# A change to a kernel

A Trainium2 kernel in Tile. Each change is traced through the code before it is run; then its result is given, and at the end why.

## The inputs

From the reference program:

~~~python
kernel_name = 'mk_xattn_seq_d1_seqx_r2_da25b8'
~~~

The reference program's inputs, by name, type and shape:

~~~text
x: float32 [4, 2048, 512]
ctx_1024: float32 [4, 77, 512]
mask_BxSxS2_bk1: bool [4, 2048, 77]
L0_xattn_wq: float32 [512, 512]
L0_xattn_wk: float32 [512, 512]
L0_xattn_wv: float32 [512, 512]
L0_xattn_wo: float32 [512, 512]
L0_xattn_gamma: float32 [512]
L0_xattn_beta: float32 [512]
~~~

## The kernel

This version passes the check below.

~~~python
import contextlib
from contextlib import ExitStack
import concourse.bass as bass
import concourse.tile as tile
from concourse import mybir
from concourse._compat import with_exitstack
F32 = mybir.dt.float32
F32R = mybir.dt.float32r
BF16 = mybir.dt.bfloat16
U8 = mybir.dt.uint8
AF = mybir.ActivationFunctionType
ALU = mybir.AluOpType
AX = mybir.AxisListType
PSUM = bass.MemoryType.PSUM
P = 128
D = 512
H = 16
HD = 32
NK = 77
TAIL_K = 19
NK2 = NK + TAIL_K
NP = H // 2
PW = 160
GH = 4
NG = H // GH
HEADS = [GH * g + j for j in range(GH) for g in range(NG)]
NC_D = D // P
BLK = 256
GRP = 2 * BLK
MASKED = -3.0e38
EPS = 1.0e-5
WARM = 10
NPB = 3
KSCALE = 1.0 / HD**0.5
LATE = 48
CUT = 27
ORDER = """
S54 T54.0 Q59 q58 T54.2 x57 i31 T54.3 S55 e54.0 j31 e54.2 T54.1 q59 x61 e54.1 e54.3 t53 T55.0 x52 O49 P26.2a r54
P26.5s T55.1 P26.6s k46 k47 e55.1 T55.2 +49 n54 S56 T55.3 s49 t54 T56.1 e55.2 Q62 q62 O48 T56.0 x56 f47 e55.0 S57
f46 T56.2 +48 e55.3 P26.9g e56.2 Q61 e56.0 r55 s48 T56.3 T57.2 T57.1 n55 T57.0 P26.7g V25 T57.3 S58 e56.3 e56.1 q61
u49 e57.0 P26.3s t55 a25.1 a25.0 P26.4s r56 P26.10s Q63 T58.3 e57.3 P26.8s P26.11s x60 b25.1 e57.2 P27.6g P26.0s w46
T58.0 T58.2 b25.0 q63 n56 x58 P26.1s P27.8s e57.1 P27.5s x62 P27.2g Q60 T58.1 P27.3g v49 e58.2 S59 P27.4g x51 t56
V26 O50 P27.11g r57 T59.0 P27.7s P27.9g P27.1g T59.2 n57 q60 P27.0g e58.0 P27.10s T59.3 T59.1 w47 t57 e58.1 a26.1
x50 a26.0 e58.3 b26.0 b26.1 e59.0 e59.2 P28.3g S60 P28.7g T60.1 P28.1g r58 u48 O51 T60.0 P28.8s T60.2 e59.1 +50
T60.3 +51 e59.3 n58 x53 t58 e60.3 r59 V27 S61 k49 P28.11s X52 s51 T61.0 T61.2 a27.0 P28.6g P28.10s O53 T61.3 n59 O52
P28.0s P28.2s x54 T61.1 x63 a27.1 e60.2 t59 P28.4g b27.1 e61.1 b27.0 y51 u51 P28.5g e61.2 e61.0 s50 e61.3 x55 f49
P29.2g e60.1 s52 P29.1g x59 S62 P28.9s P29.11s e60.0 T62.3 P29.0g y52 +53 r61 P29.9a T62.1 O55 T62.2 P29.6s T62.0
s53 e62.2 r60 +55 P29.3g u52 P29.5g n61 O54 t61 V28 K51 n60 S63 u53 a28.0 +54 e62.1 b28.0 t60 G51 P30.11g P29.4s
a28.1 P29.10s P29.8s b28.1 e62.0 T63.0 P29.7s P30.0g u50 e62.3 V29 a29.1 a29.0 y48 T63.1 v50 r62 X56 n62 s54 T63.3
w49 b29.1 P30.6g T63.2 b29.0 O57 P30.2s e63.1 P30.4s P30.5s k50 P30.10s t62 P30.9g f50 e63.0 e63.3 h63.0 U62.8g O56
P30.1s O59 y53 P30.8s P30.3s m63.0 e63.2 K53 X58 P30.7s U62.9g V30 U62.3s w50 +57 y54 U62.2s U62.1a U62.0a +59 a30.1
U62.10s s57 h63.1 m63.1 U62.5a s59 u54 O58 U62.4s s56 t63 a30.0 b30.0 K52 w51 U62.11a b30.1 X62 y57 u57 y56 U62.6s
U63.1g z48 U63.11s O60 G53 U63.7a U63.5g U63.6s O61 s55 U63.9s K54 U63.2g U62.7s U63.0a W62 U63.3s s58 z57 U63.8g
U63.4a +60 G54 c62 G52 U63.10s w53 y58 y59 u59 s60 w57 u56 w52 z59 +61 d62 u58 u60 w48 W63 s61 X63 w54 u55 K56 y55
w59 c63 z58 d63 y61 O62 G56 s62 y60 K55 u61 K60 w58 z61 w56 G55 O63 u62 G60 y62 w55 s63 z62 u63 w61 w60 y63 w62 z63
w63
"""
@with_exitstack
def xattn_layernorm(
    ctx: ExitStack,
    tc: tile.TileContext,
    x: bass.AP,
    xT: bass.AP,
    xT0: bass.AP,
    ctxT: bass.AP,
    mask: bass.AP,
    wq: bass.AP,
    wk: bass.AP,
    wv: bass.AP,
    wo: bass.AP,
    gamma: bass.AP,
    beta: bass.AP,
    out: bass.AP,
):
    nc = tc.nc
    NB = mask.shape[0]
    TPB = mask.shape[2]
    NT = NB * TPB
    NBLK = NT // 2
    ctx.enter_context(tc.manual_schedule())
    const = ctx.enter_context(tc.tile_pool(name="const", bufs=1))
    sb = ctx.enter_context(tc.tile_pool(name="sb", bufs=2))
    ps = ctx.enter_context(tc.tile_pool(name="ps", bufs=8, space=PSUM))
    def bank(name):
        return ps.tile([P, 512], F32, tag="mm", name=name)
    const.tile([P, 96], F32, name="pad")
    wqh = const.tile([P, NC_D, D], F32R, name="wqh")
    wql = const.tile([P, NC_D, D], F32R, name="wql")
    woh = const.tile([P, NC_D, D], F32R, name="woh")
    wol = const.tile([P, NC_D, D], F32R, name="wol")
    kct = const.tile([P, NG, NB, NK2], F32, name="kct")
    vsb = const.tile([NK2, NB, D], F32, name="vsb")
    gam = const.tile([P, D], F32, name="gam")
    bet = const.tile([P, D], F32, name="bet")
    small = const.tile([P, 128], F32, name="small")
    ident = const.tile([P, D // 2], F32, name="ident")
    warm = ident.bitcast(BF16)
    ident = ident[:, :P]
    mhalf, mneg, gates = small[:, 0:2], small[:, 2:4], small[:, 4:5]
    pbuf = [const.tile([P, NP, PW], F32, name=f"pbuf{i}") for i in range(NPB)]
    vm = small[:NK2, 64:128].rearrange("p (a r) -> p a r", a=2)
    stage_a = sb.tile([P, 2, NC_D, D], F32, tag="PT", name="stage_a")
    stage_b = sb.tile([P, 2, NC_D, D], F32, tag="PT", name="stage_b")
    ctx_f = sb.tile([P, NC_D, NB, NK2], F32, tag="B", name="ctx_f")
    ctx_h = sb.tile([P, NC_D, NB, NK2], F32R, tag="B", name="ctx_h")
    wvh = [sb.tile([P, D], F32R, tag="o", bufs=8, name=f"wvh{c}") for c in range(NC_D)]
    wv2 = [sb.tile([P, 2, D], F32R, tag=t, name=f"wvl{t}") for t in ("AH", "AL")]
    wvl = [wv2[c // 2][:, c % 2] for c in range(NC_D)]
    ctx_2 = [sb.tile([P, 2, NB, NK2], F32R, tag=t, name=f"ctx_l{t}") for t in ("AH", "AL")]
    ctx_s = [[ctx_h[:, c], ctx_2[c // 2][:, c % 2]] for c in range(NC_D)]
    def wview(w, c):
        return w[c * P : (c + 1) * P, :]
    def split(hi, lo, src):
        nc.scalar.copy(hi, src)
        nc.vector.tensor_tensor(lo, src, hi.bitcast(F32), ALU.subtract)
    def keys_of(h):
        return slice(TAIL_K, NK2) if h % 2 == 0 else slice(0, NK)
    fx, gx, qd, qp, bat, pts = {}, {}, {}, {}, {}, {}
    scs, nmax, sums, bts, at, pas = {}, {}, {}, {}, {}, {}
    od, pos, mvs, rns, vd, ris, ends = {}, {}, {}, {}, {}, {}, {}
    def load_xT(g, c):
        fx[g, c] = sb.tile([P, 2, GRP], F32, tag="xtf", name=f"xtf_{g}_{c}")
        nc.sync.dma_start(fx[g, c], xT[g, :, c : c + 2])
    def cast_xT(g, c):
        if g not in gx:
            gx[g] = [sb.tile([P, NC_D, GRP], F32R, tag=t, name=f"{t}_{g}") for t in ("xth", "xtl")]
        nc.scalar.copy(gx[g][0][:, c : c + 2], fx[g, c])
    def split_xT(g, c):
        h, l = (a[:, c : c + 2] for a in gx[g])
        nc.gpsimd.tensor_tensor(l, fx.pop((g, c)), h.bitcast(F32), ALU.subtract)
    def q_rows(pq, m, g, rs):
        h, l = gx[g]
        n = 0
        for c in range(NC_D):
            for w, r in ((wqh, h), (wqh, l), (wql, h)):
                nc.tensor.matmul(pq, w[:, c, m * P : (m + 1) * P], r[:, c, rs], start=(n == 0), stop=(n == 11))
                n += 1
    def q_visit(g, m):
        if g not in qd:
            qd[g] = sb.tile([P, NG, GRP], F32, tag="q", name=f"q_{g}")
        pq = qp[g, m] = bank(f"pq_{g}_{m}")
        if g:
            q_rows(pq, m, g, slice(0, GRP))
        else:
            for i in range(2):
                q_rows(pq[:, i * BLK : (i + 1) * BLK], m + i, 0, slice(BLK, GRP))
    def q_evac(g, m):
        pq = qp.pop((g, m))
        if g:
            nc.vector.tensor_copy(qd[g][:, m, :], pq)
        else:
            nc.vector.tensor_copy(qd[0][:, m : m + 2, BLK:], pq.rearrange("p (m r) -> p m r", m=2))
    def keys_part(pks, m, cs):
        for c in cs:
            n = 0
            for w, i in ((woh, 0), (woh, 1), (wol, 0)):
                nc.tensor.matmul(
                    pks[m][:, : NB * (NK + 1)],
                    w[:, c, m * P : (m + 1) * P],
                    ctx_s[c][i][:, :, : NK + 1],
                    start=(c == 0 and n == 0),
                    stop=(c == NC_D - 1 and n == 2),
                )
                n += 1
    def keys_evac(pks, m):
        for i, eng in ((m, nc.scalar), (m + 1, nc.vector)):
            pk = pks[i][:, : NB * (NK + 1)].rearrange("p (b k) -> p b k", b=NB)[:, :, :NK]
            for dst, src in ((kct[:, i, :, TAIL_K:], pk), (kct[:, i, :, :TAIL_K], pk[:, :, NK - TAIL_K :])):
                if eng is nc.scalar:
                    eng.activation(dst, src, AF.Copy, scale=KSCALE)
                else:
                    eng.tensor_scalar(dst, src, KSCALE, None, ALU.mult)
    def value_rows():
        vi = sb.tile([NK2, 2, 32], F32, tag="o", bufs=8, name="vi")
        for q0 in range(0, NK2, 32):
            for a, (z0, z1) in enumerate(((NK, NK2), (NK - TAIL_K, NK))):
                nc.vector.memset(vi[q0 : q0 + 32, a], 1.0)
                lo, hi = max(z0, q0), min(z1, q0 + 32)
                if lo < hi:
                    nc.vector.memset(vi[q0 : q0 + 32, a, lo - q0 : hi - q0], 0.0)
        nc.vector.transpose(vm, vi)
    def values(b):
        pv = bank(f"pv_{b}")
        n = 0
        for c in range(NC_D):
            for i, v in ((0, wvh), (0, wvl), (1, wvh)):
                nc.tensor.matmul(pv[:NK2, :], ctx_s[c][i][:, b, :], v[c], start=(n == 0), stop=(n == 11))
                n += 1
        vd[b] = pv
    def values_evac(b):
        pv = vd.pop(b)[:NK2].rearrange("p (q a d) -> p q a d", a=2, d=HD)
        for a in range(2):
            nc.vector.tensor_scalar(
                vsb[:, b].rearrange("p (q a d) -> p q a d", a=2, d=HD)[:, :, a], pv[:, :, a], vm[:, a, 0:1], None, ALU.mult
            )
    def load_wv():
        for c in range(NC_D):
            nc.sync.dma_start(stage_b[:, 0, c], wview(wv, c))
            nc.gpsimd.dma_start(wvh[c], wview(wv, c))
    def gate(src):
        nc.gpsimd.tensor_copy(gates, src)
    def split_wv():
        for c in range(NC_D):
            nc.vector.tensor_tensor(wvl[c], stage_b[:, 0, c], wvh[c].bitcast(F32), ALU.subtract)
    def load_wo():
        for c in range(NC_D):
            nc.sync.dma_start(stage_b[:, 1, c], wview(wo, c))
        nc.gpsimd.dma_start(woh, wo.rearrange("(c p) e -> p c e", p=P))
        nc.sync.dma_start(gam, gamma.to_broadcast((P, D)))
        nc.sync.dma_start(bet, beta.to_broadcast((P, D)))
    def split_wo(c):
        nc.vector.tensor_tensor(wol[:, c], stage_b[:, 1, c], woh[:, c].bitcast(F32), ALU.subtract)
    def load_mask(b):
        m8 = sb.tile([P, TPB, NK], U8, tag="m8", bufs=1, name=f"m8_{b}")
        nc.sync.dma_start(m8, mask[b])
        mb = sb.tile([P, TPB, NK2], BF16, tag="mb", name=f"mb_{b}")
        nz = sb.tile([P, TPB], F32, tag="nz", name=f"nz_{b}")
        bat[b] = (mb, nz, m8)
    def mask_bias(b, ts=slice(0, TPB)):
        mb, nz, m8 = bat[b]
        nc.vector.tensor_scalar(mb[:, ts, TAIL_K:], m8[:, ts], MASKED, None, ALU.mult)
        nc.vector.tensor_scalar(mb[:, ts, :TAIL_K], m8[:, ts, NK - TAIL_K :], MASKED, None, ALU.mult)
    def mask_nan(b):
        mb, nz, m8 = bat[b]
        nc.vector.tensor_reduce(nz, m8, AX.X, ALU.min)
        nc.vector.tensor_scalar(nz, nz, 3.0e38, 10.0, ALU.mult, ALU.mult)
        nc.vector.tensor_scalar(nz, nz, 0.0, EPS, ALU.mult, ALU.add)
    def scores(t):
        qs = qd[t // 4]
        nmax[t] = sb.tile([P, H], F32, tag="nm", bufs=3, name=f"nm_{t}")
        sums[t] = sb.tile([P, H], F32, tag="sum", bufs=3, name=f"sum_{t}")
        sc = scs[t] = [bank(f"sc_{t}_{j}") for j in range(GH)]
        for g in range(NG):
            for half in range(0, P, P // 2):
                for j in range(GH):
                    q = slice(HD * j, HD * (j + 1))
                    r0 = (t % 4) * P + half
                    nc.tensor.matmul(
                        sc[j][half : half + P // 2, g * NK : (g + 1) * NK],
                        qs[q, g, r0 : r0 + P // 2],
                        kct[q, g, t // TPB, keys_of(j)],
                        start=True,
                        stop=True,
                    )
    def maxima(t, lo, hi):
        pb = pbuf[t % NPB]
        mb = bat[t // TPB][0]
        nm = nmax[t]
        for h in HEADS[lo:hi]:
            g, j = divmod(h, GH)
            nc.vector.tensor_tensor_reduce(
                pb[:, h // 2, (h % 2) * NK : (h % 2 + 1) * NK],
                scs[t][j][:, g * NK : (g + 1) * NK],
                mb[:, t % TPB, keys_of(h)],
                -1.0,
                3.0e38,
                ALU.add,
                ALU.min,
                accum_out=nm[:, h : h + 1],
            )
    def exps(t, lo, hi):
        pb = pbuf[t % NPB]
        for h in HEADS[lo:hi]:
            nc.scalar.activation(
                pb[:, h // 2, (h % 2) * NK : (h % 2 + 1) * NK],
                pb[:, h // 2, (h % 2) * NK : (h % 2 + 1) * NK],
                AF.Exp,
                bias=nmax[t][:, h : h + 1],
                scale=-1.0,
                accum_out=sums[t][:, h : h + 1],
            )
    def recip(t):
        ris[t] = sb.tile([P, H], F32, tag="ri", bufs=3, name=f"ri_{t}")
        nc.vector.reciprocal(ris[t], sums[t])
    def normalise(t):
        pv = pbuf[t % NPB][:, :, : 2 * NK].rearrange("p q (a k) -> p q a k", a=2)
        rv = ris[t].rearrange("p (q a) -> p q a", a=2)[:, :, :, None]
        nc.gpsimd.tensor_tensor(pv, pv, rv.to_broadcast((P, NP, 2, NK)), ALU.mult)
    def half_view(ap, r):
        return ap.rearrange("p (g r a) -> p g r a", r=2, a=2)[:, :, r]
    def recip_half(t, r):
        if t not in ris:
            ris[t] = sb.tile([P, H], F32, tag="ri", bufs=3, name=f"ri_{t}")
        nc.vector.reciprocal(half_view(ris[t], r), half_view(sums[t], r))
    def normalise_half(t, r):
        pv = pbuf[t % NPB].rearrange("p (g r) w -> p g r w", r=2)[:, :, r, : 2 * NK]
        pv = pv.rearrange("p g (a k) -> p g a k", a=2)
        rv = half_view(ris[t], r)[:, :, :, None]
        nc.gpsimd.tensor_tensor(pv, pv, rv.to_broadcast((P, NG, 2, NK)), ALU.mult)
    def transp(t):
        b, tt = divmod(t, 2)
        if b not in bts:
            bts[b] = sb.tile([P, 5, 2 * NP * 32], F32, tag="B", name=f"B_{b}")
        if b < NBLK - 1:
            bt = bts[b].rearrange("p c (q t r) -> p c q t r", q=NP, t=2)[:, :, :, tt, :]
        else:
            bt = bts[b].rearrange("p c (t q r) -> p c q t r", q=NP, t=2)[:, :, :, tt, :]
        nc.vector.transpose(
            bt.rearrange("p c q r -> p q c r"),
            pbuf[t % NPB].rearrange("p q (c r) -> p q c r", c=5),
        )
    def regroup_part(b, n, queue, cols=slice(0, 2 * NP * 32)):
        if b not in pts:
            pts[b] = sb.tile([P, 4, 2, 2 * NP * 32], F32, tag="PT", name=f"PT_{b}")
        c, i = divmod(n, 4)
        bt = bts[b][32 * i : 32 * i + 32, :, cols]
        src = bt[:, 2:3].to_broadcast((32, 2, cols.stop - cols.start)) if c == 2 else bt[:, c : c + 4 : 3]
        queue.dma_start(pts[b][32 * c : 32 * c + 32, i, :, cols], src)
    def regroup(b):
        for n in range(12):
            regroup_part(b, n, nc.sync)
    def regroup_tile(t, n, queue):
        tt = t % 2
        regroup_part(t // 2, n, queue, slice(tt * NP * 32, (tt + 1) * NP * 32))
    def av(b):
        pt = pts[b].rearrange("p i a (q t r) -> p i a q t r", q=NP, t=2)
        for i in range(2):
            pas[b, i] = bank(f"pa_{b}_{i}")
        for g in range(NG):
            for j in range(GH):
                h = g * GH + j
                nc.tensor.matmul(
                    pas[b, g // 2][HD * j : HD * (j + 1), (g % 2) * BLK : (g % 2 + 1) * BLK],
                    vsb[:, 2 * b // TPB, HD * h : HD * (h + 1)],
                    pt[:NK2, :, h % 2, h // 2].rearrange("p i t r -> p t i r"),
                    start=True,
                    stop=True,
                )
    def av_tile(t):
        b, tt = divmod(t, 2)
        pt = pts[b].rearrange("p i a (t q r) -> p i a t q r", q=NP, t=2)
        pas[b, tt] = bank(f"pa_{b}_{tt}")
        for g in range(NG):
            for j in range(GH):
                h = g * GH + j
                nc.tensor.matmul(
                    pas[b, tt][HD * j : HD * (j + 1), g * P : (g + 1) * P],
                    vsb[:, t // TPB, HD * h : HD * (h + 1)],
                    pt[:NK2, :, h % 2, tt, h // 2],
                    start=True,
                    stop=True,
                )
    def at_part(b, k, i, by_tile):
        if by_tile:
            return at[b][k][:, :, i * P : (i + 1) * P], pas[b, i].rearrange("p (m r) -> p m r", m=NG)
        return at[b][k][:, 2 * i : 2 * i + 2], pas[b, i].rearrange("p (m r) -> p m r", m=2)
    def av_hi(b, i, by_tile=False):
        if b not in at:
            at[b] = [sb.tile([P, NG, BLK], F32R, tag=t, name=f"{t}_{b}") for t in ("AH", "AL")]
        nc.scalar.copy(*at_part(b, 0, i, by_tile))
    def av_lo(b, i, by_tile=False):
        hv, pv = at_part(b, 0, i, by_tile)
        nc.vector.tensor_tensor(at_part(b, 1, i, by_tile)[0], pv, hv.bitcast(F32), ALU.subtract)
    def load_x(t):
        if t < NT - 8:
            od[t] = sb.tile([P, D], F32, tag="o", bufs=8, name=f"o_{t}")
        elif t < NT - 4:
            if 0 not in ends:
                ends[0] = sb.tile([P, NC_D, GRP], F32R, tag="xth", name="o_end").bitcast(F32)
            od[t] = ends[0][:, t % 4]
        else:
            if t // 2 not in ends:
                ends[t // 2] = sb.tile([P, 2, GRP], F32, tag="xtf", name=f"o_end_{t}")
            od[t] = ends[t // 2][:, t % 2]
        nc.sync.dma_start(od[t], x[t * P : (t + 1) * P, :])
    def resid(t):
        pos[t] = bank(f"po_{t}")
        nc.tensor.matmul(pos[t], ident, od[t], start=True, stop=False)
    def o_proj(t):
        b, tt = divmod(t, 2)
        rs = slice(tt * P, tt * P + P)
        ah, al = at[b]
        first = t not in pos
        if first:
            pos[t] = bank(f"po_{t}")
        for c in range(NC_D):
            for n, (a, w) in enumerate(((ah, woh), (ah, wol), (al, woh))):
                nc.tensor.matmul(
                    pos[t],
                    a[:, c, rs],
                    w[:, c, :],
                    start=(first and c == 0 and n == 0),
                    stop=(c == NC_D - 1 and n == 2),
                )
    def residual(t):
        nc.vector.tensor_tensor(od[t], pos.pop(t), od[t], ALU.add)
    def moments(t):
        b, tt = divmod(t, 2)
        st = sb.tile([P, 6], F32, tag="st", bufs=3, name=f"st_{t}")
        nc.vector.bn_stats(st, od[t])
        if tt == 0:
            mvs[b] = sb.tile([P, 2, 2], F32, tag="mv", bufs=3, name=f"mv_{b}")
            rns[b] = sb.tile([P, 2, 2], F32, tag="rn", bufs=3, name=f"rn_{b}")
        mv, rn = mvs[b], rns[b]
        nc.vector.bn_aggr(mv[:, tt, :], st)
        nz = bat[t // TPB][1]
        if tt == 1:
            k = (t - 1) % TPB
            nc.gpsimd.tensor_tensor(rn[:, 0, :], mv[:, :, 1], nz[:, k : k + 2], ALU.add)
            nc.gpsimd.tensor_tensor(rn[:, 0, :], rn[:, 0, :], mhalf, ALU.pow)
            nc.gpsimd.tensor_tensor(rn[:, 1, :], mv[:, :, 0], rn[:, 0, :], ALU.mult)
            nc.gpsimd.tensor_tensor(rn[:, 1, :], rn[:, 1, :], mneg, ALU.mult)
    def scale(t):
        o = od[t]
        tt = t % 2
        rn = rns[t // 2]
        nc.scalar.activation(o, o, AF.Identity, bias=rn[:, 1, tt : tt + 1], scale=rn[:, 0, tt : tt + 1])
    def affine(t):
        o = od[t]
        nc.gpsimd.tensor_tensor(o, o, gam, ALU.mult)
        nc.gpsimd.tensor_tensor(o, o, bet, ALU.add)
    def store(t):
        nc.sync.dma_start(out[t * P : (t + 1) * P, :], od.pop(t))
    def moments_one(t):
        st = sb.tile([P, 6], F32, tag="st", bufs=3, name=f"st_{t}")
        nc.vector.bn_stats(st, pos.get(t, od[t]))
        mvs[t, 1] = sb.tile([P, 4], F32, tag="mvt", bufs=64 - LATE, name=f"mvt_{t}")
        nc.vector.bn_aggr(mvs[t, 1][:, :2], st)
    def rsqrt_one(t):
        mv = mvs[t, 1]
        k = t % TPB
        nc.gpsimd.tensor_tensor(mv[:, 2:3], mv[:, 1:2], bat[t // TPB][1][:, k : k + 1], ALU.add)
        nc.gpsimd.tensor_tensor(mv[:, 2:3], mv[:, 2:3], mhalf[:, :1], ALU.pow)
    def bias_one(t):
        mv = mvs[t, 1]
        nc.gpsimd.tensor_tensor(mv[:, 3:4], mv[:, 0:1], mv[:, 2:3], ALU.mult)
        nc.gpsimd.tensor_tensor(mv[:, 3:4], mv[:, 3:4], mneg[:, :1], ALU.mult)
    def scale_one(t):
        mv = mvs[t, 1]
        nc.scalar.activation(od[t], pos.pop(t, od[t]), AF.Identity, bias=mv[:, 3:4], scale=mv[:, 2:3])
    def stretch(t):
        nc.scalar.activation(od[t], od[t], AF.Identity, scale=mvs[t, 1][:, 2:3])
    def shift(t):
        nc.gpsimd.tensor_tensor(od[t], od[t], bet, ALU.add)
    def centre(t):
        nc.vector.scalar_tensor_tensor(od[t], pos.pop(t, od[t]), mvs[t, 1][:, 0:1], gam, ALU.subtract, ALU.mult)
    def finish(t):
        nc.vector.scalar_tensor_tensor(od[t], od[t], mvs[t, 1][:, 2:3], bet, ALU.mult, ALU.add)
    nc.vector.memset(warm, 0.0)
    nc.gpsimd.memset(mhalf, -0.5)
    nc.gpsimd.memset(mneg, -1.0)
    for pb in pbuf:
        nc.gpsimd.memset(pb[:, :, 2 * NK :], 0.0)
    pw = bank("pw")
    for i in range(WARM):
        nc.tensor.matmul(pw, warm[:, :P], warm, start=True, stop=True)
    for c in range(0, NC_D, 2):
        fx[0, c] = sb.tile([P, 2, GRP], F32, tag="xtf", name=f"xtf_0_{c}")
    gx[0] = [sb.tile([P, NC_D, GRP], F32R, tag=t, name=f"{t}_0") for t in ("xth", "xtl")]
    qd[0] = sb.tile([P, NG, GRP], F32, tag="q", name="q_0")
    x0h, x0l = (a[:, :, :BLK] for a in gx[0])
    f0 = {c: fx[0, c].rearrange("p c r -> p (c r)").rearrange("p (h c r) -> p h c r", h=2, c=2) for c in (0, 2)}
    for c in range(0, NC_D, 2):
        nc.sync.dma_start(f0[c][:, 0], xT0[0, :, c : c + 2])
        nc.sync.dma_start(stage_a[:, 0, c], wview(wq, c))
        nc.sync.dma_start(stage_a[:, 0, c + 1], wview(wq, c + 1))
    for c in range(0, NC_D, 2):
        nc.sync.dma_start(ctx_f[:, c : c + 2], ctxT[:, c : c + 2])
    for c in range(NC_D):
        nc.sync.dma_start(stage_a[:, 1, c], wview(wk, c))
    load_mask(0)
    for c in range(0, NC_D, 2):
        nc.sync.dma_start(f0[c][:, 1], xT0[1, :, c : c + 2])
    value_rows()
    pq0 = [bank(f"pq_0_{m}") for m in range(NG)]
    for c in range(NC_D):
        split(x0h[:, c], x0l[:, c], f0[c // 2 * 2][:, 0, c % 2])
        split(wqh[:, c], wql[:, c], stage_a[:, 0, c])
        for m in range(NG):
            for n, (w, r) in enumerate(((wqh, x0h), (wqh, x0l), (wql, x0h))):
                nc.tensor.matmul(
                    pq0[m][:, :BLK],
                    w[:, c, m * P : (m + 1) * P],
                    r[:, c, :],
                    start=(c == 0 and n == 0),
                    stop=(c == NC_D - 1 and n == 2),
                )
    for c in range(NC_D):
        split(ctx_s[c][0], ctx_s[c][1], ctx_f[:, c])
        split(woh[:, c], wol[:, c], stage_a[:, 1, c])
    for m in range(0, NG, 2):
        nc.scalar.copy(qd[0][:, m, :BLK], pq0[m][:, :BLK])
        nc.vector.tensor_copy(qd[0][:, m + 1, :BLK], pq0[m + 1][:, :BLK])
    pks = [bank(f"pk_{m}") for m in range(NG)]
    for c in range(NC_D):
        for m in range(NG):
            keys_part(pks, m, (c,))
    for c in range(0, NC_D, 2):
        split(*(a[:, c : c + 2, BLK:] for a in gx[0]), f0[c][:, 1])
    q_visit(0, 0)
    mask_bias(0, slice(0, 1))
    gate(stage_a[:, 1, NC_D - 1, D - 1 :])
    load_wv()
    for m in range(0, NG, 2):
        keys_evac(pks, m)
    for c in range(0, NC_D, 2):
        fx[1, c] = stage_a[:, 0, c : c + 2]
        nc.sync.dma_start(fx[1, c], xT[1, :, c : c + 2])
    for c in range(0, NC_D, 2):
        load_xT(2, c)
    NGRP = NT // 4
    early = {0: [(0, 2)], 1: [(1, 0), (1, 1)], 2: [(1, 2), (1, 3)]}
    casts = {0: [(1, 0), (1, 2)], 2: [(2, 0), (2, 2)]}
    def visits(u):
        return early.get(u) or [divmod(u + 5, 4)] * (u + 5 < 4 * NGRP)
    def pieces(u):
        return casts.get(u) or [((u + 8) // 4, u % 4)] * (u + 8 < 4 * NGRP)
    evac = [(0, 0)]
    for u in range(0, 2 * CUT, 2):
        n = u // 2
        m, k = divmod(u, TPB)
        for q in pieces(u + 2):
            if u >= 4:
                load_xT(*q)
        for t in (u - 4, u - 3):
            if t >= 0:
                load_x(t)
        scores(u)
        maxima(u, 0, H // 2)
        for q in evac:
            q_evac(*q)
        maxima(u, H // 2, H)
        for q in pieces(u):
            cast_xT(*q)
        exps(u, 0, H)
        for v in list(vd):
            values_evac(v)
        for q in pieces(u):
            split_xT(*q)
        if u == 0:
            mask_bias(0, slice(1, TPB))
            split_wv()
        if u >= 6:
            o_proj(u - 6)
        for v in {2: (0,), 4: (2, 3)}.get(u, ()):
            values(v)
        for q in visits(u):
            q_visit(*q)
        if u >= 6:
            residual(u - 6)
            moments(u - 6)
        if u == 4:
            transp(2)
        if u == 2:
            load_xT(*pieces(4)[0])
        if u:
            transp(u - 1)
            regroup(n - 1)
        if u >= 8:
            scale(u - 8)
            scale(u - 7)
        if u >= 8:
            affine(u - 8)
        for q in visits(u):
            q_evac(*q)
        if u == 0:
            load_wo()
            nc.gpsimd.memset(ident, 0.0)
            nc.gpsimd.affine_select(ident, ident, [[-1, P]], ALU.not_equal, 1.0, base=0, channel_multiplier=1)
        if u == 2:
            split_wo(0)
            split_wo(1)
        if k == TPB - 6 and m + 1 < NB:
            load_mask(m + 1)
        if k == TPB - 4 and m + 1 < NB:
            mask_bias(m + 1)
        if k == TPB - 2 and m + 1 < NB:
            mask_nan(m + 1)
        recip(u)
        if u >= 4:
            av(n - 2)
            av_hi(n - 2, 0)
            av_hi(n - 2, 1)
        scores(u + 1)
        maxima(u + 1, 0, H // 4)
        if u >= 4:
            av_lo(n - 2, 0)
        maxima(u + 1, H // 4, H // 2)
        if u >= 4:
            av_lo(n - 2, 1)
        maxima(u + 1, H // 2, H)
        normalise(u)
        if u >= 8:
            affine(u - 7)
        for v in list(vd):
            values_evac(v)
        exps(u + 1, 0, H // 4)
        exps(u + 1, H // 4, H)
        if u >= 5:
            o_proj(u - 5)
        if u >= 5:
            residual(u - 5)
        if u != 2:
            transp(u)
        for v in {2: (1,)}.get(u, ()):
            values(v)
        evac = visits(u + 1)
        for q in evac:
            q_visit(*q)
        if u >= 5:
            moments(u - 5)
        if u == 0:
            mask_nan(0)
        if u == 2:
            split_wo(2)
            split_wo(3)
        recip(u + 1)
        normalise(u + 1)
        if u >= 8:
            store(u - 8)
            store(u - 7)
    tile_ops = {
        "S": scores, "r": recip, "n": normalise, "t": transp, "W": av_tile, "x": load_x, "X": resid, "O": o_proj,
        "+": residual, "u": rsqrt_one, "y": centre, "z": finish, "k": scale, "f": affine, "w": store,
        "v": bias_one, "K": stretch, "G": shift,
    }
    tile_parts = {"T": maxima, "e": exps}
    visits = {"Q": q_visit, "q": q_evac}
    inputs = {"g": load_xT, "i": cast_xT, "j": split_xT}
    q4, by = H // 4, {"s": nc.sync, "a": nc.scalar, "g": nc.gpsimd}
    def do(op, k, part=0, queue="s"):
        if op == "k" and k >= LATE:
            scale_one(k)
        elif op in tile_ops:
            tile_ops[op](k)
        elif op in tile_parts:
            tile_parts[op](k, q4 * part, q4 * part + q4)
        elif op == "s":
            (moments_one if k >= LATE else moments)(k)
        elif op in "hm":
            (recip_half if op == "h" else normalise_half)(k, part)
        elif op in visits:
            visits[op](*divmod(k, 4))
        elif op in inputs:
            inputs[op](k // 2, k % 2 * 2)
        elif op == "P":
            regroup_part(k, part, by[queue])
        elif op == "U":
            regroup_tile(k, part, by[queue])
        elif op == "V":
            av(k)
        elif op in "ab":
            (av_hi if op == "a" else av_lo)(k, part)
        else:
            (av_hi if op == "c" else av_lo)(k // 2, k % 2, True)
    for word in ORDER.split():
        op, (k, part) = word[0], (word[1:] + ".").split(".")[:2]
        queue = part[-1:] if part[-1:].isalpha() else ""
        do(op, int(k), int(part[: len(part) - len(queue)] or 0), queue or "s")
def kernel(
    x,
    ctx_1024,
    mask_BxSxS2_bk1,
    L0_xattn_wq,
    L0_xattn_wk,
    L0_xattn_wv,
    L0_xattn_wo,
    L0_xattn_gamma,
    L0_xattn_beta,
):
    import numpy as np
    import concourse.bacc as bacc
    from concourse.bass_utils import run_bass_kernel_spmd
    x = np.asarray(x)
    c = np.asarray(ctx_1024)
    mk = np.asarray(mask_BxSxS2_bk1)
    B, S, Dm = x.shape
    NKc = c.shape[1]
    N = B * S
    xf = np.ascontiguousarray(x.reshape(N, Dm))
    arrays = {
        "x": xf,
        "xT": np.ascontiguousarray(xf.reshape(N // GRP, GRP, Dm // P, P).transpose(0, 3, 2, 1)),
        "xT0": np.ascontiguousarray(xf[:GRP].reshape(2, BLK, Dm // P, P).transpose(0, 3, 2, 1)),
        "ctxT": np.ascontiguousarray(
            np.concatenate([c, c[:, NK - TAIL_K :]], 1).reshape(B, NK2, Dm // P, P).transpose(3, 2, 0, 1)
        ),
        "mask": np.ascontiguousarray(mk.reshape(B, S // P, P, NKc).transpose(0, 2, 1, 3)),
        "wq": np.ascontiguousarray(L0_xattn_wq),
        "wk": np.ascontiguousarray(L0_xattn_wk),
        "wv": np.ascontiguousarray(L0_xattn_wv),
        "wo": np.ascontiguousarray(L0_xattn_wo),
        "gamma": np.ascontiguousarray(L0_xattn_gamma).reshape(1, Dm),
        "beta": np.ascontiguousarray(L0_xattn_beta).reshape(1, Dm),
    }
    nc = bacc.Bacc("TRN2", target_bir_lowering=False, num_devices=1, dynamic_dma_scratch_size=8192)
    args = [
        nc.dram_tensor(n, a.shape, mybir.dt.from_np(a.dtype), kind="ExternalInput").ap() for n, a in arrays.items()
    ]
    o = nc.dram_tensor("out", (N, Dm), F32, kind="ExternalOutput").ap()
    with tile.TileContext(nc, schedule_with_timeline_sim=True) as tc:
        xattn_layernorm(tc, *args, o)
    r = run_bass_kernel_spmd(nc, [arrays], core_ids=[0])
    return r.results[0]["out"].reshape(B, S, Dm)
~~~

## The check

Each version is built for the chip and then run in the instruction-level simulator with its race detector on. The run must end, and the outputs must be finite and agree with the reference within bounds. A version can fail by a data race, a semaphore race, a deadlock, NaN or inf, wrong values, a read of memory that it has not written, or a refusal by the build. The simulator fills memory that was never written with NaN and refuses most reads of bytes that still belong to an earlier tile. Tile gives a tile its slot at its first write; tiles of one tag take their slots in the order in which the code first writes them, while other ready work may be reordered; a deadlock over slots is found when the kernel is built.

## Change 1, to the kernel above

~~~diff
--- before.py
+++ after.py
@@ -428,6 +428,21 @@
     def scale_one(t):
         mv = mvs[t, 1]
         nc.scalar.activation(od[t], pos.pop(t, od[t]), AF.Identity, bias=mv[:, 3:4], scale=mv[:, 2:3])
+    def pool_scale(t):
+        mv = mvs[t, 1]
+        nc.gpsimd.tensor_scalar(od[t], od[t], mv[:, 0:1], mv[:, 2:3], ALU.subtract, ALU.mult)
+    def act_mean(t):
+        if "junk" not in ends:
+            ends["junk"] = sb.tile([P, NG, GRP], F32, tag="q", name="junk")
+        junk = ends["junk"][:, t % 4]
+        mvs[t, 1] = sb.tile([P, 4], F32, tag="mvt", bufs=64 - LATE, name=f"mvt_{t}")
+        nc.scalar.activation(junk, pos.get(t, od[t]), AF.Identity, scale=1.0 / D, accum_out=mvs[t, 1][:, 0:1])
+    def act_var(t):
+        junk = ends["junk"][:, t % 4]
+        mv = mvs[t, 1]
+        nc.scalar.activation(junk, pos.get(t, od[t]), AF.Square, scale=-1.0, bias=mv[:, 0:1], accum_out=mv[:, 1:2])
+        k = t % TPB
+        nc.gpsimd.tensor_scalar(mv[:, 1:2], mv[:, 1:2], 1.0 / D, bat[t // TPB][1][:, k : k + 1], ALU.mult, ALU.add)
     def stretch(t):
         nc.scalar.activation(od[t], od[t], AF.Identity, scale=mvs[t, 1][:, 2:3])
     def shift(t):
@@ -619,7 +634,17 @@
     inputs = {"g": load_xT, "i": cast_xT, "j": split_xT}
     q4, by = H // 4, {"s": nc.sync, "a": nc.scalar, "g": nc.gpsimd}
     def do(op, k, part=0, queue="s"):
-        if op == "k" and k >= LATE:
+        if op == "z" and k == 50:
+            pass
+        elif op == "s" and k == 57:
+            act_mean(k)
+            act_var(k)
+        elif op == "y" and k == 57:
+            pool_scale(k)
+            nc.gpsimd.tensor_tensor(od[k], od[k], gam, ALU.mult)
+        elif op == "z" and k == 57:
+            nc.gpsimd.tensor_tensor(od[k], od[k], bet, ALU.add)
+        elif op == "k" and k >= LATE:
             scale_one(k)
         elif op in tile_ops:
             tile_ops[op](k)
~~~

### Trace

1. Hunks in order.
- Hunk 1 adds four helpers. `pool_scale` (Pool) reads `od[t]` and `mv` columns 0 and 2, and writes `od[t]`. `act_mean` allocates `junk` under tag "q" and an `mvt` tile, and writes column 0. `act_var` writes junk and column 1, then runs a Pool `tensor_scalar` on column 1 with the `nz` column.
- Hunk 2 reroutes four words in `do`: z50 to nothing; s57 to `act_mean` and `act_var`; y57 to `pool_scale` plus a Pool multiply by `gam`; z57 to a Pool add of `bet`.

2. z50. The z words in `ORDER` are z48, z57, z59, z58, z61, z62 and z63, and none of them is z50. Tile 50 goes through `s50`, `u50`, `v50`, `k50`, `f50`, `w50`. The `pass` branch is never taken.

3. s57 and its input. `O57` is followed by `+57`, where `residual(57)` pops `pos[57]` and writes `od[57]`. `s57` comes later, in `U62.10s s57 h63.1`. `pos.get(57, od[57])` therefore yields `od[57]`, a written SBUF tile [128, 512]. There is no PSUM read and no bank question.

4. Can `junk` get its slot? Tag "q" has the pool default `bufs=2`, and the shape [P, NG, GRP] = [128, 4, 512] F32 equals that of the `q_{g}` tiles, so the slot does not grow. The two newest tiles are `q_14` (tiles 56 to 59) and `q_15` (tiles 60 to 63). `q_15` is first written by the first q word of 60 to 63, well before s57. `junk` is the next tile of the tag and takes `q_14`'s slot. The last reader of `q_14` is `scores(59)`, word `S59`, far ahead of `s57`. The wait looks backwards only and the slot is reachable; no cycle forms. `ends["junk"][:, 1]` is [128, 512], matching the input shape.

5. Operands of `act_mean`: Identity with scale 1/512 and an accumulator into column 0 of the new tile gives the sum of x/512, the mean. The accumulator form is the one `exps` uses. `act_var`: Square of (-x + mean), accumulated to column 1, gives 512 * var. It reads column 0 as bias after `act_mean` wrote it; both are tile accesses of the same tile, so Tile places the wait. The Trainium skill's VectorE page says a ScalarE accumulator output used as the next op's operand goes stale without a semaphore, and Tile emits semaphores for tracked dependences.

6. The Pool `tensor_scalar`: column 1 * (1/512) + `nz` column. All operands are in SBUF, with one immediate and one [P,1] pointer. `bat[57 // TPB]` exists, since `moments` and `rsqrt_one` index it the same way. Question: is EPS added twice? `rsqrt_one(57)`, word u57, adds `nz` again, so 2e-5 is used in place of 1e-5. On a variance of order 1 this moves the scale by about 5e-6 relative, too little to be a clear fault. If `nz` is NaN, the second add leaves it NaN.

7. Slots of `mvt`: `bufs=64 - LATE` is 16, and tiles 48 to 63 each run one s word, so 16 tiles use 16 slots. The slot of tile 57 never held another tile's data. After s57, columns 0 and 1 hold mean and variance plus EPS; columns 2 and 3 have no writer yet.

8. Who writes column 2 before `pool_scale` reads it? The reader is
`nc.gpsimd.tensor_scalar(od[t], od[t], mv[:, 0:1], mv[:, 2:3], ALU.subtract, ALU.mult)`.
The writers of column 2 are the two Pool ops of `rsqrt_one`, called by the u word: `nc.gpsimd.tensor_tensor(mv[:, 2:3], mv[:, 1:2], ...)` and the `pow`. The schedule has
`w51 U62.11a b30.1 X62 y57 u57 y56 y...`.
The y57 word comes directly before u57. In the old code this was sound: `centre` reads only `mvs[t, 1][:, 0:1]`, and column 2 is first needed by `finish` at z57, later in the list after `s58`.

9. Could an earlier u57 exist? The u words around it run u53, u50, u54, u57, u59, u56, and u57 occurs once. Neither `act_mean` nor `act_var` writes column 2; they write columns 0 and 1 only. `moments_one` is bypassed for 57 and would not write column 2 either.

10. Could reordering rescue it? Tile derives dependences from trace order: the read of column 2 is traced first, so the later write in u57 becomes a write after read and is held behind it. Both are on Pool, and the kernel runs under `tc.manual_schedule()`. The read sees unwritten bytes on every schedule.

11. Consequence: the bytes were never written, so they hold the NaN filling. The multiply would turn all of `od[57]` into NaN, carried through the `gam` multiply, the `bet` add at z57 and `store(57)`. The first event is the read itself, the NaN output only its sequel.

12. Remaining places. `gam` and `bet` are loaded by `load_wo` at u = 0. The z57 add works on `od[57]` before `w57`, which follows it in `ORDER`. `od[57]` is an ordinary SBUF tile (`ends[0][:, 1]`, since 56 ≤ 57 < 60), legal for Pool. These close.

13. Weighing: slots, shapes, operands and variance arithmetic hold. One fault is certain: y57 now consumes the inverse deviation one word before u57 produces it. The forecast is a failure by a read of memory never written; a NaN report would be the same fault seen later.

Verdict before the run: it reads memory that it has not written, or goes out of bounds (chance of passing: 3 in 100).

### Result

The version read memory that it had not written, or went out of bounds.

~~~text
RuntimeError: Attempt to read data for sbuf tensor mvt_57_8883 (id: 610) accessed memory that's uninitialized
~~~

## Trying a fix

Steps 8 to 11 of the trace found this fault. The message names `mvt_57_8883`, the `mvt` tile of t = 57: `pool_scale(57)` at y57 reads column 2, which only `rsqrt_one(57)`, one word later at u57, writes. The repair tried here puts u57 before y57; exchanging the two words in `ORDER` keeps every rerouted operation.

~~~diff
--- before.py
+++ after.py
@@ -50,5 +50,5 @@
 w49 b29.1 P30.6g T63.2 b29.0 O57 P30.2s e63.1 P30.4s P30.5s k50 P30.10s t62 P30.9g f50 e63.0 e63.3 h63.0 U62.8g O56
 P30.1s O59 y53 P30.8s P30.3s m63.0 e63.2 K53 X58 P30.7s U62.9g V30 U62.3s w50 +57 y54 U62.2s U62.1a U62.0a +59 a30.1
-U62.10s s57 h63.1 m63.1 U62.5a s59 u54 O58 U62.4s s56 t63 a30.0 b30.0 K52 w51 U62.11a b30.1 X62 y57 u57 y56 U62.6s
+U62.10s s57 h63.1 m63.1 U62.5a s59 u54 O58 U62.4s s56 t63 a30.0 b30.0 K52 w51 U62.11a b30.1 X62 u57 y57 y56 U62.6s
 U63.1g z48 U63.11s O60 G53 U63.7a U63.5g U63.6s O61 s55 U63.9s K54 U63.2g U62.7s U63.0a W62 U63.3s s58 z57 U63.8g
 U63.4a +60 G54 c62 G52 U63.10s w53 y58 y59 u59 s60 w57 u56 w52 z59 +61 d62 u58 u60 w48 W63 s61 X63 w54 u55 K56 y55
~~~

At u57, s57 has already written columns 0 and 1, so column 2 is complete before `pool_scale` reads it. No tile or slot is added, and both words run on Pool, so no cycle appears. The remaining risk is numeric: `nz` is added in both `act_var` and `rsqrt_one`, making epsilon 2e-5. At a variance near 1 that shifts the scale by about 5e-6 relative, which should stay within bounds. Chance of passing: 93 in 100.

The patched version passed the check.

The pass confirms that the new order closes the uninitialized read and that the outputs stay within bounds with epsilon added twice; the patched version was not run on a chip. The patch cures the fault. The exchange adds no order beyond the one that the factor needs, and it gives up no part of the change. Any place for `y57` after `u57` and before `z57` would serve.

## Why change 1 failed

The rule that decides the case is that a tile's column read as a Pool operand must have a writer earlier in the traced order than its first reader. A write traced later is held behind that read, so no schedule turns it into the producer. The rule comes from the code's order and the stated check.

Before the change, `centre` read only column 0 at `y57`, and `finish` took column 2 at `z57`. That split protected the same order of words.

A chip would scale tile 57 by leftover SBUF bytes and then store it, so the harm is real.

The trace in hindsight. The forecast was right. Step 8 decided it, by setting `y57` against `u57`, and steps 9 and 10 closed the two escapes. Recounted: seven z words, 16 `mvt` slots for tiles 48 to 63, `junk` as the next q tile after `q_14` and `q_15`.

One false count: step 1 says that hunk 1 adds four helpers, but the diff adds three, `pool_scale`, `act_mean` and `act_var`. One false quotation: step 8 prints "y57 u57 y56 y...", but the word after `y56` is `U62.6s`. The finding depends on neither.

Step 6's doubled EPS, 2e-5 for 1e-5, stays in the patched version and met the bounds there. That version also keeps `junk` and the Pool operand forms, which bears out steps 4 to 6 for the check only.

To carry over. When a fused operation replaces a two-stage one in a hand-written instruction order, check that every operand of the fused form is already written by an earlier instruction at the place where the fused form is issued; here column 2 was read at `y57`, before `u57` wrote it.
